# A change to a kernel

A Trainium2 kernel in Tile. Each change is traced through the code before it is run; then its result is given, and at the end why.

## The reference

~~~python
import numpy as np
import jax
import jax.numpy as jnp
def _softmax(x, axis=-1):
    return jax.nn.softmax(x, axis=axis)
def _gelu(x):
    return jax.nn.gelu(x, approximate=True)
def _silu(x):
    return jax.nn.silu(x)
def _sigmoid(x):
    return jax.nn.sigmoid(x)
def _layernorm(x, axis=-1, eps=1e-5):
    m = jnp.mean(x, axis=axis, keepdims=True)
    v = jnp.var(x, axis=axis, keepdims=True)
    return (x - m) / jnp.sqrt(v + eps)
def _scatter_add(tgt, idx, src, axis=0):
    return tgt.at[idx].add(src)
def _segment_sum(src, seg, n):
    return jax.ops.segment_sum(src, seg, n)
kernel_name = 'mk_adj_seq_d1_adj_256_870abe'
def setup_inputs(seed: int = 0):
    np.random.seed(seed)
    _w = jnp.asarray
    def _rec_inputs():
        import jax
        import jax.numpy as jnp
        _gk = jax.random.key(seed)
        x = -9.806e-05 + 1 * jax.random.normal(jax.random.fold_in(_gk, 1), (16, 1024, 256), jnp.float32)
        _a = jax.random.bernoulli(jax.random.fold_in(_gk, 2), 0.00390625, (1024, 1024))
        _a = jnp.logical_or(_a, jnp.swapaxes(_a, -1, -2))
        _a = jnp.logical_or(_a, jnp.eye(1024, dtype=bool))
        _af = _a.astype(jnp.float32)
        _af = _af * jax.random.uniform(jax.random.fold_in(_gk, 3), (1024, 1024), jnp.float32, 0.05, 0.189921)
        adj = _af
        return x, adj
    x, adj = _rec_inputs()
    def _L0_gnn_setup():
        import jax, jax.numpy as jnp
        import numpy as np
        B, C, D = (16, 128, 256)
        key = jax.random.key(seed)
        ks = jax.random.split(key, 12)
        s = 0.05
        return {'h_t': jax.random.normal(ks[0], (B, C, D), jnp.float32), 'A_a': jax.random.normal(ks[1], (C, C), jnp.float32) * s, 'A_m': jax.random.normal(ks[2], (C, C), jnp.float32) * s, 'W1': jax.random.normal(ks[3], (2 * D, D), jnp.float32) * s, 'b1': jax.random.normal(ks[4], (D,), jnp.float32) * s, 'W2': jax.random.normal(ks[5], (D, 1), jnp.float32) * s, 'b2': jax.random.normal(ks[6], (1,), jnp.float32) * s, 'Wa': jax.random.normal(ks[7], (D, D), jnp.float32) * s, 'ba': jax.random.normal(ks[8], (D,), jnp.float32) * s, 'Wm': jax.random.normal(ks[9], (D, D), jnp.float32) * s, 'bm': jax.random.normal(ks[10], (D,), jnp.float32) * s, 'beta1': jnp.float32(1.0), 'beta2': jnp.float32(1.0), 'beta3': jnp.float32(1.0)}
    _L0_gnn_all = _L0_gnn_setup()
    _L0_gnn_in = {k: v for k, v in _L0_gnn_all.items() if k in ('W1', 'b1', 'W2', 'b2', 'Wa', 'ba', 'Wm', 'bm', 'beta1', 'beta2', 'beta3', )}
    del _L0_gnn_all
    return {
        "x": x,
        "adj": adj,
        "L0_gnn_W1": _L0_gnn_in["W1"],
        "L0_gnn_b1": _L0_gnn_in["b1"],
        "L0_gnn_W2": _L0_gnn_in["W2"],
        "L0_gnn_b2": _L0_gnn_in["b2"],
        "L0_gnn_Wa": _L0_gnn_in["Wa"],
        "L0_gnn_ba": _L0_gnn_in["ba"],
        "L0_gnn_Wm": _L0_gnn_in["Wm"],
        "L0_gnn_bm": _L0_gnn_in["bm"],
        "L0_gnn_beta1": _L0_gnn_in["beta1"],
        "L0_gnn_beta2": _L0_gnn_in["beta2"],
        "L0_gnn_beta3": _L0_gnn_in["beta3"],
    }
def reference(x, adj, L0_gnn_W1, L0_gnn_b1, L0_gnn_W2, L0_gnn_b2, L0_gnn_Wa, L0_gnn_ba, L0_gnn_Wm, L0_gnn_bm, L0_gnn_beta1, L0_gnn_beta2, L0_gnn_beta3):
    import jax
    import jax.numpy as jnp
    def _L0_gnn_ref(h_t, A_a, A_m, W1, b1, W2, b2, Wa, ba, Wm, bm, beta1, beta2, beta3):
        import jax, jax.numpy as jnp
        import numpy as np
        B, C, D = (16, 128, 256)
        d = h_t.shape[-1]
        pre_u = jnp.einsum('bud,dk->buk', h_t, W1[:d])
        pre_v = jnp.einsum('bvd,dk->bvk', h_t, W1[d:])
        hidden = jax.nn.relu(pre_u[:, :, None, :] + pre_v[:, None, :, :] + b1)
        S = jax.nn.sigmoid(jnp.einsum('buvk,ko->buvo', hidden, W2)[..., 0] + b2[0])
        a_t = jnp.einsum('buv,bud->bvd', S * A_a, h_t)
        m_t = jnp.einsum('uv,bud->bvd', A_m, h_t) * h_t
        z_t = beta1 * h_t + beta2 * (jnp.einsum('bvd,de->bve', a_t, Wa) + ba) + beta3 * (jnp.einsum('bvd,de->bve', m_t, Wm) + bm)
        return z_t
    x = _L0_gnn_ref(x, adj, adj, L0_gnn_W1, L0_gnn_b1, L0_gnn_W2, L0_gnn_b2, L0_gnn_Wa, L0_gnn_ba, L0_gnn_Wm, L0_gnn_bm, L0_gnn_beta1, L0_gnn_beta2, L0_gnn_beta3)
    return x
~~~

## The kernel

This version passes the check below.

~~~python
from contextlib import ExitStack
import concourse.bass as bass
import concourse.tile as tile
from concourse import bass_isa, mybir
from concourse._compat import with_exitstack
FP = mybir.dt.float32
FR = mybir.dt.float32r
I32 = mybir.dt.int32
AF = mybir.ActivationFunctionType
ALU = mybir.AluOpType
AX = mybir.AxisListType
P = 128
@with_exitstack
def kernel_body(
    ctx: ExitStack,
    tc: tile.TileContext,
    x: bass.AP,
    xT: bass.AP,
    adj: bass.AP,
    adjT: bass.AP,
    W1: bass.AP,
    b1: bass.AP,
    W2: bass.AP,
    b2: bass.AP,
    Wa: bass.AP,
    ba: bass.AP,
    Wm: bass.AP,
    bm: bass.AP,
    beta1: bass.AP,
    beta2: bass.AP,
    beta3: bass.AP,
    out: bass.AP,
):
    nc = tc.nc
    B, N, D = x.shape
    NT = N // P
    DC = D // P
    GB = 4
    NG = B // GB
    GD = GB * D
    W = 64
    NW = P // W
    TW = 5
    E = TW * P
    S = 24
    U = W // 2
    V = 16
    FROM = [0, 11, 24, 37, 48]
    NEW = [0] + [v + V for v in FROM[:-1]]
    RC = 4 + S
    BIG = float(N * N)
    assert D == 256 and DC == 2 and NW == 2 and S % 8 == 0 and FROM[-1] + V == W and len(FROM) == TW
    const = ctx.enter_context(tc.tile_pool(name="const", bufs=1))
    dram = ctx.enter_context(tc.tile_pool(name="dram", bufs=1, space=bass.MemoryType.DRAM))
    table = [dram.tile([N, 2 * GD], FP, name=f"table{g}") for g in range(NG)]
    adj_flat = adjT.rearrange("v (u one) -> (v u) one", one=1)
    x_rows = x.rearrange("b n d -> n b d")
    xT_rows = xT.rearrange("b (c p) n -> p (b c) n", p=P)
    def load_rows(src, n, name, engine=nc.scalar, at_=None):
        t = const.tile([P, n], FP, name=name) if at_ is None else at_
        engine.dma_start(t, bass.AP(tensor=src.tensor, offset=src.offset, ap=[[0, P], [1, n]]))
        return t
    def load_weights(src, name, engine=nc.scalar):
        t = const.tile([P, DC, D], FP, name=name)
        engine.dma_start(t, src.rearrange("(c p) k -> p c k", p=P))
        return t
    w_u = load_weights(W1[0:D], "w_u")
    def fixed(shape, name, dt=FP):
        return const.tile(shape, dt, name=name)
    ones = fixed([P, 2], "ones")
    nc.vector.memset(ones[:, 0:1], 1.0)
    nc.vector.memset(ones[:, 1:2], -1.0)
    nc.scalar.activation(fixed([P, 2], "gated"), ones, AF.Sigmoid)
    ukey = fixed([P, N], "ukey")
    nc.vector.tensor_tensor_scan(ukey, ones[:, 0:1].to_broadcast([P, N]), ones[:, 1:2].to_broadcast([P, N]),
                                 float(N + 1), ALU.mult, ALU.add)
    upto = fixed([P, E], "upto")
    nc.vector.tensor_scalar(upto, ukey[:, :E], -1.0, float(N), ALU.mult, ALU.add)
    rows32 = fixed([P, 32], "rows32")
    nc.vector.transpose(rows32, upto[:, :32])
    row = rows32[:, 0:1]
    for q in range(1, P // 32):
        sl = slice(32 * q, 32 * q + 32)
        nc.vector.tensor_scalar(row[sl], row[sl], float(32 * q), None, ALU.add)
    sides = fixed([P, NW], "sides")
    nc.vector.tensor_scalar(sides[:, 0:1], row, float(W), None, ALU.is_lt)
    nc.vector.tensor_scalar(sides[:, 1:2], row, float(W), None, ALU.is_ge)
    late = sides[:, 1:2]
    inw = fixed([P, 1], "inw")
    nc.vector.scalar_tensor_tensor(inw, late, -float(W), row, ALU.mult, ALU.add)
    bounds = fixed([P, 2, TW], "bounds")
    for j in range(TW):
        nc.gpsimd.memset(bounds[:, 0, j:j + 1], float(NEW[j]))
        nc.gpsimd.memset(bounds[:, 1, j:j + 1], float(FROM[j]))
    reached = fixed([P, TW], "reached")
    nc.vector.tensor_scalar(reached, bounds[:, 0, :], inw, None, ALU.is_le)
    start_ = fixed([P, TW], "start_")
    nc.vector.tensor_scalar(start_, upto[:, :TW], float(P), BIG, ALU.mult, ALU.add)
    nc.vector.tensor_tensor(start_, start_, reached, ALU.mult)
    nc.vector.tensor_scalar(start_, start_, -BIG, None, ALU.add)
    until = fixed([P, 1], "until")
    nc.vector.tensor_scalar(bounds[:, 1, :], bounds[:, 1, :], inw, None, ALU.is_le, ALU.add, accum_out=until)
    nc.vector.tensor_scalar(until, until, float(P), None, ALU.mult)
    place = fixed([P, TW, V], "place")
    for j in range(TW):
        nc.gpsimd.tensor_copy(place[:, j, :], upto[:, FROM[j]:FROM[j] + V])
    ident = fixed([P, P], "ident")
    nc.vector.tensor_scalar(ident, upto[:, :P], row, None, ALU.is_equal)
    slot, nth = fixed([P, E], "slot"), upto[:, :S]
    known = fixed([P, 3], "known")
    nc.vector.tensor_scalar(known[:, 0:1], row, float(N), -BIG, ALU.mult, ALU.add)
    nc.gpsimd.tensor_copy(known[:, 1:2], inw)
    nc.gpsimd.memset(known[:, 2:3], float(N + 1))
    for j in range(TW):
        for half in range(2):
            nc.gpsimd.tensor_copy(
                slot[:, j * P + half * W:j * P + half * W + W].rearrange("p (e f g) -> p e f g", e=2, f=8),
                upto[:, j * P:(j + 1) * P].rearrange("p (e g half f) -> p half e f g", e=2, g=4, half=2)[:, half ^ j % 2])
    spot = fixed([P, 2], "spot")
    before = fixed([P, P], "before")
    for j in range(2):
        nc.vector.scalar_tensor_tensor(before, slot[:, j * P:(j + 1) * P], float(-j * P), ident, ALU.add, ALU.mult,
                                       accum_out=spot[:, j:j + 1])
    nc.vector.tensor_scalar(before, upto[:, :P], row, None, ALU.is_gt)
    nc.vector.tensor_scalar(before[:, W:], before[:, W:], late, None, ALU.mult)
    slot_of = fixed([P, NW, TW], "slot_of")
    for j in range(2):
        nc.vector.tensor_scalar(slot_of[:, 0, j::2], upto[:, j:TW:2], float(P), spot[:, j:j + 1], ALU.mult, ALU.add)
    nc.vector.tensor_copy(slot_of[:, 1, :], slot_of[:, 0, :])
    nc.gpsimd.tensor_scalar(slot, slot, 0.5, None, ALU.add)
    unit = fixed([P, P], "unit", FR)
    nc.vector.tensor_scalar(unit, upto[:, :P], 0.0, None, ALU.is_ge)
    edge = fixed([P, 1], "edge")
    nc.vector.tensor_scalar(edge, inw, 0.0, None, ALU.is_equal)
    def spread(parts, v):
        nc.vector.tensor_copy(parts, v)
        nc.vector.tensor_tensor(parts[W:], v[W:], parts[W:].bitcast(FP), ALU.subtract)
        nc.vector.tensor_scalar(parts, parts.bitcast(FP), edge, None, ALU.mult)
    b1_p = fixed([P, D], "b1_p", FR)
    bias_p = fixed([P, D], "bias_p", FR)
    uidx = const.tile([P, NT * NW, TW], I32, name="uidx")
    vidx = const.tile([P, NT * NW, TW], I32, name="vidx")
    val = const.tile([P, NT * NW, TW], FP, name="val")
    onehot = const.tile([P, NT * NW, TW, V], mybir.dt.bfloat16, name="onehot")
    whose = const.tile([P, NT * NW, E], mybir.dt.uint8, name="whose")
    thr = const.tile([P, NT], FP, name="thr")
    rest = const.tile([P, NT], FP, name="rest")
    taken = const.tile([P, NT], FP, name="taken")
    nc.gpsimd.memset(val, 0.0)
    turns = const.tile([P, NT + 1], I32, name="turns")
    main = ctx.enter_context(ExitStack())
    gat = main.enter_context(tc.tile_pool(name="gat", bufs=1))
    one = main.enter_context(tc.tile_pool(name="one", bufs=1))
    big = main.enter_context(tc.tile_pool(name="big", bufs=2))
    hts = main.enter_context(tc.tile_pool(name="hts", bufs=1))
    wk = main.enter_context(tc.tile_pool(name="wk", bufs=3))
    lst = ExitStack()
    lists_done = lst.close
    lst = lst.enter_context(tc.tile_pool(name="lst", bufs=1))
    psc = main.enter_context(tc.tile_pool(name="psc", bufs=2, space=bass.MemoryType.PSUM))
    psa = main.enter_context(tc.tile_pool(name="psa", bufs=1, space=bass.MemoryType.PSUM))
    psm = main.enter_context(tc.tile_pool(name="psm", bufs=3, space=bass.MemoryType.PSUM))
    def small(name):
        return psm.tile([P, 512], FP, name="misc")
    def aside(vt):
        return psc.tile([P, GD], FP, name="pc") if vt < EARLY - 1 else small("pl")
    NF = 8
    at_slot, free = {}, list(range(NF))
    EARLY = 4
    fetched = []
    for i in range(NF):
        fetched.append(gat.tile([P, 2 * GD], FP, name=f"fetched{i}"))
    for unset in (fetched[NF - 3][:, :GD], fetched[NF - 2], fetched[NF - 1][:, GD:]):
        nc.gpsimd.memset(unset, 0.0)
    Rs = [lst.tile([P, RC], FP, name=f"R{i}") for i in range(EARLY)]
    for R in Rs:
        nc.gpsimd.tensor_copy(R[:, 1:4], known)
    def lists(vt):
        key = fetched[vt + 1][:, :N] if vt < EARLY else lst.tile([P, N], FP, name="key", bufs=1)
        nc.sync.dma_start(key, adjT[vt * P:(vt + 1) * P, :])
        yield "load"
        R = Rs[vt % EARLY]
        top = R[:, 4:]
        unread = whose[:, vt * NW:(vt + 1) * NW, :].rearrange("p w e -> p (w e)")[:, :N]
        for c in range(0, N, N if vt < EARLY else N // 2):
            c = slice(c, c + (N if vt < EARLY else N // 2))
            nc.vector.scalar_tensor_tensor(key[:, c], key[:, c], 0.0, ukey[:, c], ALU.not_equal, ALU.mult)
            yield "op"
        yield "slot"
        nc.scalar.activation(unread, key, AF.Sign, accum_out=rest[:, vt:vt + 1])
        yield "cut"
        cand = lst.tile([P, N // P, 8], FP, name="cand", bufs=2)
        for c in range(N // P):
            nc.vector.max(cand[:, c, :], key[:, c * P:(c + 1) * P])
            if c < N // P - 1:
                yield "op"
        yield "cut"
        cut = lst.tile([P, 1], FP, name="cut", bufs=2)
        nc.vector.tensor_reduce(cut, cand[:, :, 7], AX.X, ALU.max)
        yield "op"
        keys = cand.rearrange("p c e -> p (c e)")
        nc.vector.scalar_tensor_tensor(keys, keys, cut, keys, ALU.is_ge, ALU.mult)
        yield "op"
        for s in range(0, S, 8):
            nc.vector.max(top[:, s:s + 8], keys)
            yield "op"
            if s + 8 < S:
                nc.vector.scalar_tensor_tensor(keys, keys, top[:, s + 7:s + 8], keys, ALU.is_lt, ALU.mult)
                yield "op"
        used = lst.tile([P, S + 1], FP, name="used", bufs=4)
        many = lst.tile([P, 1], FP, name="many", bufs=4)
        nc.vector.tensor_scalar(used[:, :S], top, 0.0, None, ALU.is_gt, ALU.add, accum_out=many)
        yield "op"
        ahead_ = lst.tile([P, TW], FP, name="ahead", bufs=4)
        nc.vector.tensor_scalar(ahead_, reached, many, None, ALU.mult)
        yield "step"
        pw = aside(vt)
        nc.tensor.matmul(pw[:, :TW], before, ahead_, start=True, stop=False)
        nc.tensor.matmul(pw[:, :TW], ident, start_, start=False, stop=True)
        yield "wait"
        first = R[:, 0:1]
        nc.vector.tensor_reduce(first, pw[:, :TW], AX.X, ALU.max)
        yield "op"
        held = taken[:, vt:vt + 1]
        nc.vector.tensor_scalar(held, first, -1.0, until, ALU.mult, ALU.add)
        yield "op"
        nc.vector.tensor_scalar(held, held, 0.0, many, ALU.max, ALU.min)
        yield "op"
        span = lst.tile([P, 2], FP, name="span", bufs=4)
        nc.vector.tensor_scalar(span[:, 0:1], held, 0.5, None, ALU.mult)
        yield "op"
        nc.vector.scalar_tensor_tensor(span[:, 1:2], held, -0.5, first, ALU.mult, ALU.subtract)
        yield "cut"
        nc.vector.scalar_tensor_tensor(used, upto[:, :S + 1], held, R[:, 3:], ALU.is_equal, ALU.mult,
                                       accum_out=thr[:, vt:vt + 1])
        yield "op"
        RR = lst.tile([P, NW, RC], FP, name="RR", bufs=2)
        nc.vector.tensor_tensor(RR, R.unsqueeze(1).to_broadcast([P, NW, RC]), sides.unsqueeze(2).to_broadcast([P, NW, RC]),
                                ALU.mult)
        mark = lst.tile([P, E], FP, name="made", bufs=1)
        few = lst.tile([P, E], mybir.dt.uint8, name="few", bufs=2)
        yield "slot"
        nc.scalar.activation(mark, slot, AF.Abs, bias=span[:, 1:2])
        nc.scalar.activation(mark, mark, AF.Sign, bias=span[:, 0:1], scale=-1.0)
        nc.scalar.activation(mark, mark, AF.Relu)
        yield "step"
        nc.scalar.copy(few, mark)
        for w in range(NW):
            for h in range(2):
                nc.sync.dma_start(whose[h * W:(h + 1) * W, vt * NW + w, :], few[w * W:(w + 1) * W])
        pe = aside(vt)
        for j in range(TW):
            nc.tensor.matmul(pe[:, j * NW * RC:(j + 1) * NW * RC], mark[:, j * P:(j + 1) * P],
                             RR.rearrange("p w r -> p (w r)"), start=True, stop=True)
        M = NW * TW
        L = lst.tile([P, M, RC], FP, name="L", bufs=2)
        nc.scalar.copy(L.rearrange("p (w j) r -> p w j r", w=NW),
                       pe[:, :M * RC].rearrange("p (j w r) -> p w j r", w=NW, r=RC))
        yield "wait"
        s_of = lst.tile([P, M], FP, name="s_of", bufs=2)
        nc.vector.tensor_tensor(s_of, slot_of.rearrange("p w j -> p (w j)"), L[:, :, 0], ALU.subtract)
        yield "op"
        eq = lst.tile([P, M, S], FP, name="eq", bufs=1)
        nc.vector.tensor_tensor(eq, nth.unsqueeze(1).to_broadcast([P, M, S]),
                                s_of.unsqueeze(2).to_broadcast([P, M, S]), ALU.is_equal)
        yield "op"
        nc.vector.tensor_tensor(eq, eq, L[:, :, 4:], ALU.mult)
        yield "op"
        k_of = lst.tile([P, M], FP, name="k_of", bufs=2)
        nc.vector.tensor_reduce(k_of, eq, AX.X, ALU.add)
        yield "op"
        sl = slice(vt * NW, (vt + 1) * NW)
        nc.vector.tensor_scalar(uidx[:, sl].rearrange("p w j -> p (w j)"), k_of, -1.0, float(N), ALU.mult, ALU.add)
        yield "op"
        nc.vector.tensor_tensor(k_of, L[:, :, 1], k_of, ALU.subtract)
        yield "op"
        nc.vector.tensor_scalar(vidx[:, sl].rearrange("p w j -> p (w j)"), k_of, BIG + N + vt * P * N, None, ALU.add)
        yield "op"
        wanted.extend((i, j) for i in range(vt * NW, (vt + 1) * NW) for j in range(TW))
        yield "cut"
        col = L.rearrange("p (w j) r -> p w j r", w=NW)
        nc.vector.tensor_tensor(
            onehot[:, sl], place.unsqueeze(1).to_broadcast([P, NW, TW, V]),
            col[:, :, :, 2:3].to_broadcast([P, NW, TW, V]), ALU.is_equal)
    wanted = []
    def fetch_val(n):
        for i, j in wanted[:n]:
            nc.gpsimd.indirect_dma_start(
                out=val[:, i, j:j + 1], out_offset=None, in_=adj_flat,
                in_offset=bass.IndirectOffsetOnAxis(ap=vidx[:, i, j:j + 1], axis=0),
                bounds_check=N * N - 1, oob_is_err=False)
        del wanted[:n]
    longest = const.tile([P, NT], FP, name="longest")
    def count_rest():
        most = const.tile([P, 1], FP, name="most")
        nc.vector.tensor_reduce(most, longest, AX.X, ALU.max)
        nc.vector.tensor_copy(turns[:, :NT], longest)
        nc.vector.tensor_copy(turns[:, NT:], most)
    due = {}
    def after(step, f):
        due.setdefault(step, []).append(f)
    FIRST = 6
    order = [(g, vt) for some in (range(FIRST), range(FIRST, NT)) for g in range(2) for vt in some]
    again = [(g, vt) for g in range(2) for vt in range(FIRST, NT)]
    order += [(g, vt) for g in range(2, NG) for vt in range(NT)]
    hTs = {}
    NH = NT + 2
    def hT_places(pool, n, first=0):
        return [pool.tile([P, GB, DC, P], FP, name=f"hT{first + i}") for i in range(n)]
    wide = hts.tile([P, GB, DC, N], FP, name="wide")
    hT_free = hT_places(hts, NH - NT)
    flat = list(hT_free)
    def drop_hT(k, step=None):
        t = hTs.pop(k)
        if step is None:
            hT_free.append(t)
        else:
            after(step, lambda: hT_free.append(t))
    def load_hT(k, engine=nc.sync):
        g, nt = k
        hTs[k] = hT_free.pop(0)
        engine.dma_start(hTs[k].rearrange("p b c n -> p (b c) n"),
                         xT_rows[:, g * GB * DC:(g + 1) * GB * DC, nt * P:(nt + 1) * P])
    def copy_h(k, engine=nc.scalar):
        g, nt = k
        engine.dma_start(table[g][nt * P:(nt + 1) * P, GD:].rearrange("n (b d) -> n b d", b=GB),
                            x_rows[nt * P:(nt + 1) * P, g * GB:(g + 1) * GB, :])
    def half_product(p, hT, wt, h, begun):
        for bb in range(2):
            for i in range(DC):
                nc.tensor.matmul(p[:, bb * D:(bb + 1) * D], hT[:, 2 * h + bb, i, :], wt[:, i, :],
                                 start=(i == 0 and not begun), stop=(i == DC - 1), skip_group_check=begun)
    def add_row(p, parts):
        nc.tensor.matmul(p, unit, parts.unsqueeze(1).to_broadcast([P, 2, D]),
                         start=True, stop=False, skip_group_check=True)
    behind = []
    def copied(step, t, p):
        if ROOM <= step < BS * T - 4 and step % T in BEHIND or step == BS * T - 7:
            behind.append((t, p))
        else:
            nc.scalar.copy(t, p)
    def rows(k, tab=None):
        g, nt = k
        for h in range(2):
            step = yield
            c = slice(2 * h * D, (2 * h + 2) * D)
            p = small("p")
            half_product(p, hTs[k], w_u, h, False)
            t = big.tile([P, 2 * D], FP, name=f"tab{h}") if tab is None else tab[:, c]
            copied(step, t, p)
            if h == 1 and k in again:
                drop_hT(k, step + 1 if tab is None else None)
            if tab is None:
                after(step + 1, lambda t=t, c=c: nc.sync.dma_start(table[g][nt * P:(nt + 1) * P, c], t))
        if tab is not None:
            after(step + 1, lambda: nc.sync.dma_start(table[g][nt * P:(nt + 1) * P, :GD], tab))
    cuts = {}
    def halves(k):
        X = cuts[k] = [big.tile([P, GD], FR, name="X", bufs=3)]
        if k >= APART:
            for h in range(2):
                step = yield
                c = slice(2 * h * D, (2 * h + 2) * D)
                p = small("p")
                add_row(p, b1_p)
                half_product(p, hTs[order[k]], w_v, h, True)
                nc.scalar.copy(X[0][:, c], p)
                step = yield
                nc.tensor.matmul(p, minus[0], X[0][:, c], start=False, stop=True, skip_group_check=True)
                if h == 0:
                    X.append(big.tile([P, GD], FR, name="X", bufs=3))
                copied(step, X[1][W:, c], X[0][W:, c].bitcast(FP))
                for w in range(NW):
                    copied(step, X[w][(1 - w) * W:(2 - w) * W, c], p[w * W:(w + 1) * W])
            return
        low = one.tile([P, GD], FP, name="low")
        for h in range(2):
            step = yield
            c = slice(2 * h * D, (2 * h + 2) * D)
            p = small("p")
            add_row(p, b1_p)
            half_product(p, hTs[order[k]], w_v, h, True)
            nc.scalar.copy(X[0][:, c], p)
            nc.scalar.copy(low[:, c], p)
        after(step + (2 if k else 1), lambda: nc.vector.tensor_tensor(low, low, X[0].bitcast(FP), ALU.subtract))
        step = yield
        X.append(big.tile([P, GD], FR, name="X", bufs=3))
        copied(step, X[1][W:], X[0][W:].bitcast(FP))
        for w in range(NW):
            step = yield
            copied(step, X[w][(1 - w) * W:(2 - w) * W], low[w * W:(w + 1) * W])
    engines = mybir.EngineType
    main.enter_context(tc.manual_schedule(
        engines={engines.PE, engines.DVE, engines.Activation, engines.Pool, engines.SP}))
    def do(step):
        for f in due.pop(step, ()):
            f()
    def go(gen, step):
        try:
            gen.send(step)
        except StopIteration:
            pass
    T = TW * NW
    BS = NG * NT
    EVS = 3
    ROOM, MORE, LISTS, AHEAD = 10, 3, 110, 14
    BEHIND = (5, 6, 7, 8)
    APART, minus = 24, []
    def where(n):
        k, s = divmod(n, T)
        w, j = divmod(s, TW)
        return k, *order[k], w, j
    def fetch(n):
        k, g, vt, w, j = where(n)
        at_slot[n] = free.pop(0)
        nc.gpsimd.indirect_dma_start(
            out=fetched[at_slot[n]], out_offset=None, in_=table[g],
            in_offset=bass.IndirectOffsetOnAxis(ap=uidx[:, vt * NW + w, j:j + 1], axis=0),
            bounds_check=N - 1, oob_is_err=False)
    def whole(pieces):
        return (said for said in pieces if said not in ("op", "slot"))
    made = [whole(lists(vt)) if vt < EARLY else lists(vt) for vt in range(NT)]
    turn = [(g, vt) for g in range(2) for vt in (*range(FIRST, NT), *range(FIRST))]
    tabs = [fetched[0][:, :GD], fetched[NF - 1][:, :GD], *(f[:, GD:] for f in fetched)]
    for nt in range(NT):
        hTs[0, nt] = wide[:, :, :, nt * P:(nt + 1) * P]
    for b in range(GB):
        nc.sync.dma_start(wide[:, b], xT_rows[:, b * DC:(b + 1) * DC, :])
        for vt in ((), (0, 1), (2,), (3,))[b]:
            next(made[vt])
    w_v = load_weights(W1[D:2 * D], "w_v", nc.sync)
    spare_ = hT_free.pop()
    spare = spare_.rearrange("p b c n -> p b (c n)")
    b1_b = load_rows(b1, D, "b1_b", nc.sync, spare[:, 0])
    w2_b = load_rows(W2, D, "w2_b", nc.sync)
    b2_b = load_rows(b2, 1, "b2_b", nc.sync)
    COPIES = 4
    for i in range(COPIES):
        copy_h(turn[i], nc.sync)
    script = ("r r 0 0", "r r 1 0 0", "r r 1", "r 0 0", "r r 1", "0 2 r 1", "0 0 r r", "1 2 r 1", "v r r 2", "r 1 3",
              "h 2 1 1", "h 2 2 3", "f 2 2 2 k w h h h", "m 3 w 3 3 3 s")
    begun_rows = {}
    marks, pcs, accs, evs, hbs, LTs, lefts = {}, {}, {}, {}, {}, {}, {}
    def load_mark(q):
        marks[q] = big.tile([P, E], FR, name="mark")
        nc.scalar.copy(marks[q], whose[:, order[q // NW][1] * NW + q % NW, :])
    def warm(times):
        acc = psa.tile([P, 2, D], FP, name="acc")
        for i in range(times):
            nc.tensor.matmul(acc, unit, b1_p.unsqueeze(1).to_broadcast([P, 2, D]), start=True, stop=True)
    def scale_bias():
        nc.vector.tensor_scalar(ba_b, ba_b, be2, None, ALU.mult)
        nc.vector.scalar_tensor_tensor(bias, bias, be3, ba_b, ALU.mult, ALU.add)
        spread(bias_p, bias)
        nc.vector.tensor_scalar(ba_c, ba_c, be2, None, ALU.mult)
        nc.vector.scalar_tensor_tensor(bias_c, bias_c, be3, ba_c, ALU.mult, ALU.add)
        hT_free.append(spare_)
    m = 0
    piece = None
    parts = halves(0)
    for t, turns_ in enumerate(script):
        step = t - 100
        do(step)
        for c in turns_.split():
            if c == "r":
                k = turn[m % NT]
                if m < NT:
                    begun_rows[k] = rows(k, tabs[m])
                    next(begun_rows[k])
                go(begun_rows[k], step)
                if m > NT and m - NT + COPIES <= NT:
                    copy_h(turn[m - NT + COPIES - 1], nc.sync)
                m += 1
            elif c == "h":
                go(parts, step)
            elif c == "v":
                fetch_val(3)
                spread(b1_p, b1_b)
                next(parts)
            elif c == "f":
                for n in range(NF):
                    fetch(n)
                    if n > 2:
                        fetch_val(1)
                bias = load_rows(bm, D, "bias", nc.sync, spare[:, 1])
                ba_b = load_rows(ba, D, "ba_b", nc.sync, spare[:, 2])
                bias_c, ba_c = fixed([P, DC], "bias_c"), fixed([P, DC], "ba_c")
                nc.sync.dma_start(bias_c, bm.rearrange("(c p) -> p c", p=P))
                nc.sync.dma_start(ba_c, ba.rearrange("(c p) -> p c", p=P))
                be1 = load_rows(beta1, 1, "be1", nc.sync)
                be2 = load_rows(beta2, 1, "be2", nc.sync)
                be3 = load_rows(beta3, 1, "be3", nc.sync)
            elif c == "k":
                load_hT(turn[NT])
            elif c == "s":
                scale_bias()
            elif c == "m":
                load_mark(0)
            elif c == "w":
                warm(6)
            else:
                next(made[int(c)], None)
    do(len(script) - 100)
    def scale_weights():
        nc.scalar.activation(w_a, w_a, AF.Copy, scale=be2)
        nc.scalar.activation(w_m, w_m, AF.Copy, scale=be3)
    def expand(n):
        k, g, vt, w, j = where(n)
        pcs[n] = psc.tile([P, GD], FP, name="pc")
        for h in range(2):
            c = slice(2 * h * D, (2 * h + 2) * D)
            nc.tensor.matmul(pcs[n][:, c], marks[n // TW][:, j * P:(j + 1) * P], cuts[k][w][:, c],
                             start=True, stop=True)
    def left_adj(n):
        k, g, vt, w, j = where(n)
        i = vt * NW + w
        lefts[n] = wk.tile([P, 2 * GB - 1, V], FP, name="left", bufs=5)
        nc.scalar.activation(lefts[n][:, 1::GB, :],
                             onehot[:, vt * NW + w, j, :].unsqueeze(1).to_broadcast([P, GB // 2, V]),
                             AF.Copy, scale=val[:, vt * NW + w, j:j + 1])
    running = []
    def piece_of(r, n):
        said = next(r[0], None)
        if said is None:
            running.remove(r)
        else:
            r[1:] = said not in ("slot", "step"), n + {"load": 8, "wait": 2, "slot": 1, "step": 1}.get(said, 0)
    def fill(n, gap=True):
        for r in running:
            if r[1] == gap and r[2] <= n:
                piece_of(r, n)
                break
    def add(n):
        t = fetched[at_slot[n]][:, :GD]
        nc.vector.tensor_tensor(t, t, pcs.pop(n), ALU.add)
    def gate(n):
        t = fetched[at_slot[n]][:, :GD].rearrange("p (b d) -> p b d", b=GB)
        sc = wk.tile([P, GB], FP, name="sc")
        for b in range(GB):
            fill(n)
            nc.vector.scalar_tensor_tensor(t[:, b, :], t[:, b, :], 0.0, w2_b,
                                           ALU.max, ALU.mult, accum_out=sc[:, b:b + 1])
        gt = wk.tile([P, GB], FP, name="gt")
        nc.scalar.activation(gt, sc, AF.Sigmoid, bias=b2_b)
        if n + 1 < total:
            left_adj(n + 1)
        for b in range(GB):
            nc.scalar.activation(lefts[n][:, 2 * b, :], lefts[n][:, 1 + b // 2 * GB, :],
                                 AF.Copy, scale=gt[:, b:b + 1])
    def aggregate(n):
        left, f = lefts.pop(n), fetched[at_slot[n]]
        i, r = divmod(n, 2)
        if r == 0:
            accs[i] = psa.tile([P, 2, D], FP, name="acc")
        for b in range(GB):
            nc.tensor.matmul(accs[i][b * 2 * V:(b + 1) * 2 * V, r, :],
                             left[:, 2 * b - b % 2:2 * b - b % 2 + 2].rearrange("p k v -> p (k v)"),
                             f[:, GD + b * D:GD + (b + 1) * D], start=(r == 0), stop=True, skip_group_check=True)
    def pair_end(i):
        evs[i] = one.tile([P, 2, D], FP, name=f"ev{i % EVS}")
        nc.scalar.copy(evs[i], accs.pop(i))
    def turn_over(k, w, q, step):
        if w == 0 and q == 0:
            LTs[k] = one.tile([P, GB, 2, DC, P], FP, name="LT")
        LT = LTs[k]
        apart = k == BS - 1 and w == NW - 1
        n = k * T + w * TW
        def turn(c, of, v0, v1):
            pt = small("pt").rearrange("p (k v) -> p k v", v=W)
            for j in of:
                i, r = divmod(n + j, 2)
                nc.tensor.matmul(pt[:, :, FROM[j]:FROM[j] + V], evs[i][:, r, c * P:(c + 1) * P], ident,
                                 is_transpose=True, start=(j == of[0]), stop=True, skip_group_check=True)
            copied(step, LT[:, :, :, c, w * W + v0:w * W + v1].rearrange("p b k v -> p (b k) v"), pt[:, :, v0:v1])
        if apart:
            of = [j for j, v in enumerate(FROM) if v < (q + 1) * U and v + V > q * U]
            for c in range(DC):
                turn(c, of, q * U, (q + 1) * U)
            v = slice(w * W + q * U, w * W + (q + 1) * U)
        else:
            turn(q, range(TW), 0, W)
            if not q:
                return
            v = slice(w * W, (w + 1) * W)
        def times_h():
            m = LT.rearrange("p (b two) k c n -> p b (two k c) n", two=2)[:, :, DC:3 * DC, v]
            h = hTs[order[k]].rearrange("p (b two) c n -> p b (two c) n", two=2)[:, :, :, v]
            nc.vector.tensor_tensor(m, m, h, ALU.mult)
            if apart and q == 1:
                drop_hT(order[k])
        after(step + (1 if k == BS - 1 or w else 2), times_h)
    def block_end(k):
        g, vt = order[k]
        LT, hT = LTs[k], hTs[order[k]]
        def scale_h():
            for e in range(DC):
                nc.scalar.activation(hT[:, :, e, :], hT[:, :, e, :], AF.Identity, scale=be1, bias=bias_c[:, e:e + 1])
        def turned_h(pz, h):
            for bb in range(2):
                for e in range(DC):
                    nc.tensor.matmul(pz[:, bb * D + e * P:bb * D + (e + 1) * P], hT[:, 2 * h + bb, e, :], ident,
                                     is_transpose=True, start=False, stop=True, skip_group_check=True)
        step = yield
        if k < BS - 2:
            scale_h()
        for h in range(2):
            for i, wt in ((1, w_a), (0, w_m)):
                step = yield
                if k == BS - 2 and h == i == 0:
                    scale_h()
                if i:
                    pz = small("pz")
                elif k < BS - 2:
                    turned_h(pz, h)
                for bb in range(2):
                    for c in range(DC):
                        nc.tensor.matmul(pz[:, bb * D:(bb + 1) * D], LT[:, 2 * h + bb, i if bb else 1 - i, c, :], wt[:, c, :],
                                         start=(i == 1 and bb == 0 and c == 0), stop=True, skip_group_check=True)
            if k == BS - 2:
                turned_h(pz, h)
            o = big.tile([P, 2, D], FP, name="z", bufs=4)
            copied(step, o.rearrange("p b d -> p (b d)"), pz)
            b = g * GB + 2 * h
            after(step + 1, lambda o=o, b=b: nc.sync.dma_start(
                out[b:b + 2, vt * P:(vt + 1) * P, :].rearrange("b p d -> p b d"), o))
        del LTs[k]
        drop_hT(order[k], step + 1)
    tails = [(0, W, 0), (0, W, 1), (W, U, 2), (W + U, U, 3)]
    def tail_rows(t, v, m, f):
        g, vt = order[BS - 1]
        for i in range(P // m):
            b = g * GB + i + (f * P // m if m == W else 0)
            yield hbs[BS - 1][i * m:(i + 1) * m, f, :], t[b, vt * P + v:vt * P + v + m, :]
    pzs = []
    def with_bias(p, parts):
        nc.tensor.matmul(p, unit, bias_p.unsqueeze(1).to_broadcast([P, 2, D]), start=True, stop=False, skip_group_check=True)
        pzs.extend(p[:, i * 2 * D // parts:] for i in range(parts))
    def tail(parts, step):
        LT, hb = LTs[BS - 1], hbs[BS - 1]
        v, m, f = parts[0]
        c = P // m
        n = len(parts) * D
        pz = pzs.pop(0)
        for i, wt in ((1, w_a), (0, w_m)):
            for r in range(len(parts)):
                for d in range(DC):
                    for b in range(c):
                        bb = r * c + b
                        nc.tensor.matmul(pz[b * m:(b + 1) * m, r * D:(r + 1) * D], LT[:, bb, i if bb % 2 else 1 - i, d, v:v + m],
                                         wt[:, d, :], start=False, stop=(i == 0 and d == DC - 1), skip_group_check=True)
            if i:
                step = yield
        def add():
            z = hb[:, f:f + len(parts), :]
            nc.vector.scalar_tensor_tensor(z, z, be1, pz[:, :n].rearrange("p (r d) -> p r d", d=D), ALU.mult, ALU.add)
            for part in parts:
                for i, (z, o) in enumerate(tail_rows(out, *part)):
                    (nc.scalar if i % 2 else nc.sync).dma_start(o, z)
        after(step + 1, add)
    advance = {0: (3,), 2: (3,), 4: (3,)}
    start_list = dict(zip((7, 14, 44, 82), range(EARLY, NT)))
    at, pending = {}, []
    def plan(blocks, ns):
        for k, pieces in zip(blocks, ns):
            pending.append((pieces[0], k))
            at.update((n, k) for n in pieces)
    plan(turn[NT:], ((4, 6), (9, 11), (13, 18), (19, 21), (23, 28), (29, 31), (33, 38), (39, 41)))
    for g, first in ((2, 60), (3, 140)):
        plan([(g, vt) for vt in range(NT)], ((first + 9 + 10 * i, first + 14 + 10 * i) for i in range(NT)))
    pending.extend((order.index(k) * T - T + 1, k) for k in again)
    pending.sort()
    ending = parts = piece = last = None
    def made_rows(n):
        nonlocal piece, last
        while pending and (pending[0][1] in hTs or hT_free and pending[0][0] - (AHEAD if n >= T else 6) <= n):
            k = pending.pop(0)[1]
            if k not in hTs:
                load_hT(k, nc.sync)
        if n in at:
            if at[n] != last:
                last = at[n]
                copy_h(last, nc.sync)
                piece = rows(last)
                next(piece)
            go(piece, n)
    def products(n, k, s):
        nonlocal ending, parts
        made_rows(n)
        if n < ROOM and s in (7, 8):
            turn_over(k, 0, s - 7, n)
        if k + 1 < BS and s in ((0, 1, 2, 5) if k + 1 >= APART else (0, 2, 5, 6, 7) if n >= ROOM else (0, 2, 3, 5, 6)):
            if s == 0:
                parts = halves(k + 1)
                next(parts)
            go(parts, n)
        if s == 8 and n >= ROOM:
            for q in range(2):
                turn_over(k, 0, q, n)
        early = 2 * (k == BS - 1)
        if s + early in (4, 5, 6, 7) and k:
            if s + early == 4:
                ending = block_end(k - 1)
                next(ending)
                go(ending, n)
            go(ending, n)
        if s + early // 2 == 2 and k:
            for q in range(2):
                turn_over(k - 1, 1, q, n)
    for n in range(2):
        expand(n)
    left_adj(0)
    total = BS * T
    ahead = NF
    add(0)
    def refill():
        nonlocal ahead
        while free and ahead < total:
            fetch(ahead)
            ahead += 1
    def gather_in(n):
        aggregate(n)
        free.append(at_slot.pop(n))
        refill()
        fetch_val(1 + (n % 3 == 0))
        if n % 2:
            ends.append(n // 2)
    def pair_ends():
        while ends:
            pair_end(ends.pop(0))
    done, ends = 0, []
    def gather_to(last_in):
        nonlocal done
        while done < min(last_in, total):
            gather_in(done)
            done += 1
    for n in range(total - 3):
        k, s = divmod(n, T)
        if n < ROOM:
            gather_to(n - 1)
        pair_ends()
        if n % TW == (n < ROOM) and n // TW + 1 < total // TW:
            load_mark(n // TW + 1)
        expand(n + 2)
        if n >= ROOM:
            fill(n, False)
        products(n, k, s)
        if n >= ROOM and n % 2 == 0:
            gather_to(n)
        add(n + 1)
        gate(n)
        while behind:
            nc.scalar.copy(*behind.pop(0))
        do(n)
        if n == 0:
            for i in advance[0]:
                next(made[i], None)
            load_hT(turn[NT + 1])
            next(made[EARLY])
            w_a, w_m = load_weights(Wa, "w_a", nc.sync), load_weights(Wm, "w_m", nc.sync)
            after(10, scale_weights)
        if n == total - 6:
            hbs[BS - 1] = next(t for t in hT_free if t in flat).rearrange("p b c n -> p b (c n)")
            for v, m, f in tails:
                for h, o in tail_rows(x, v, m, f):
                    nc.sync.dma_start(h, o)
        for i in advance.get(n, ()) if n else ():
            next(made[i], None)
        if n in start_list:
            running.append([made[start_list[n]], True, n])
            piece_of(running[-1], n)
        if n < ROOM:
            fill(n, False)
        if n == LISTS:
            assert not running and all(next(x, None) is None for x in made)
            lists_done()
            more = main.enter_context(tc.tile_pool(name="more", bufs=1))
            flat.extend(hT_places(more, MORE, NH))
            hT_free.extend(flat[-MORE:])
            minus.append(more.tile([P, P], FR, name="minus"))
            nc.vector.tensor_scalar(minus[0], ident, -1.0, None, ALU.mult)
        if n == 120:
            nc.vector.tensor_tensor(rest, rest, taken, ALU.subtract)
            nc.gpsimd.partition_all_reduce(longest, rest, P, bass_isa.ReduceOp.max)
            after(n + 12, count_rest)
    k, n = BS - 1, total - 3
    pair_ends()
    expand(n + 2)
    for q in range(2):
        turn_over(k, 0, q, n - 1)
    gather_to(n)
    add(n + 1)
    gate(n)
    n += 1
    with_bias(small("pz"), 1)
    end = tail(tails[:2], n)
    next(end)
    gather_to(n)
    pair_ends()
    add(n + 1)
    do(n - 1)
    go(end, n)
    with_bias(psc.tile([P, GD], FP, name="pc")[:, :2 * D], 2)
    gate(n)
    do(n)
    n += 1
    gather_to(n)
    gate(n)
    turn_over(k, 1, 0, n - 1)
    gather_to(total)
    pair_ends()
    do(n)
    end = tail(tails[2:3], n)
    next(end)
    turn_over(k, 1, 1, n)
    go(end, n)
    n += 1
    end = tail(tails[3:], n)
    next(end)
    do(n)
    go(end, n)
    do(n + 1)
    assert not due and not hTs and all(next(x, None) is None for x in made)
    main.close()
    any_left = nc.values_load(turns[0:1, NT:NT + 1], min_val=0, max_val=N,
                              skip_runtime_bounds_check_because="a count of at most N")
    with tc.If(any_left > 0):
        with ExitStack() as s2:
            fb = s2.enter_context(tc.tile_pool(name="fb", bufs=1))
            fw = s2.enter_context(tc.tile_pool(name="fw", bufs=2))
            b1_f = load_rows(b1, D, "fb_b1", nc.sync, fb.tile([P, D], FP, name="fb_b1"))
            fps = s2.enter_context(tc.tile_pool(name="fps", bufs=1, space=bass.MemoryType.PSUM))
            for vt in range(NT):
                hb = fb.tile([P, B, D], FP, name="fb_h")
                nc.sync.dma_start(hb, x_rows[vt * P:(vt + 1) * P, :, :])
                pvb = fb.tile([P, B, D], FP, name="fb_pv")
                for b in range(B):
                    hT = fw.tile([P, DC, P], FP, name="fb_hT")
                    nc.sync.dma_start(hT, xT_rows[:, b * DC:(b + 1) * DC, vt * P:(vt + 1) * P])
                    pp = fps.tile([P, D], FP, name="fb_pp")
                    for c in range(DC):
                        nc.tensor.matmul(pp, hT[:, c, :], w_v[:, c, :], start=(c == 0), stop=(c == DC - 1))
                    nc.vector.tensor_tensor(pvb[:, b, :], pp, b1_f, ALU.add)
                adj_b = fb.tile([P, N], FP, name="fb_adj")
                nc.sync.dma_start(adj_b, adjT[vt * P:(vt + 1) * P, :])
                key = fb.tile([P, N], FP, name="fb_key")
                nc.vector.scalar_tensor_tensor(key, adj_b, 0.0, ukey, ALU.not_equal, ALU.mult)
                nc.vector.scalar_tensor_tensor(key, key, thr[:, vt:vt + 1], key, ALU.is_lt, ALU.mult)
                am = fb.tile([P, 2, B, D], FP, name="fb_am")
                nc.vector.memset(am, 0.0)
                f = fb.tile([P, 2 * GD], FP, name="fb_f")
                nc.vector.memset(f, 0.0)
                n_turns = nc.values_load(turns[0:1, vt:vt + 1], min_val=0, max_val=N,
                                         skip_runtime_bounds_check_because="a count of at most N")
                with tc.For_i(0, n_turns, 1):
                    top = fw.tile([P, 8], FP, name="fb_top")
                    nc.vector.max(top, key)
                    idx = fw.tile([P, 1], I32, name="fb_idx")
                    nc.vector.tensor_scalar(idx, top[:, 0:1], -1.0, float(N), ALU.mult, ALU.add)
                    v1 = fw.tile([P, 1], FP, name="fb_val")
                    pick = fw.tile([P, N], FP, name="fb_pick", bufs=1)
                    nc.vector.scalar_tensor_tensor(pick, ukey, top[:, 0:1], adj_b, ALU.is_equal, ALU.mult,
                                                   accum_out=v1)
                    nc.vector.scalar_tensor_tensor(key, key, top[:, 0:1], key, ALU.is_lt, ALU.mult)
                    for g in range(NG):
                        nc.gpsimd.indirect_dma_start(
                            out=f, out_offset=None, in_=table[g],
                            in_offset=bass.IndirectOffsetOnAxis(ap=idx, axis=0),
                            bounds_check=N - 1, oob_is_err=False)
                        sc = fw.tile([P, GB], FP, name="fb_sc")
                        for b in range(GB):
                            hid = fw.tile([P, D], FP, name="fb_hid")
                            nc.vector.tensor_tensor(hid, f[:, b * D:(b + 1) * D], pvb[:, g * GB + b, :], ALU.add)
                            nc.vector.scalar_tensor_tensor(hid, hid, 0.0, w2_b, ALU.max, ALU.mult,
                                                           accum_out=sc[:, b:b + 1])
                        wt = fw.tile([P, GB], FP, name="fb_wt")
                        nc.scalar.activation(wt, sc, AF.Sigmoid, bias=b2_b)
                        nc.vector.tensor_scalar(wt, wt, v1, None, ALU.mult)
                        for b in range(GB):
                            hu = f[:, GD + b * D:GD + (b + 1) * D]
                            gb = g * GB + b
                            nc.vector.scalar_tensor_tensor(am[:, 0, gb, :], hu, v1, am[:, 0, gb, :],
                                                           ALU.mult, ALU.add)
                            nc.vector.scalar_tensor_tensor(am[:, 1, gb, :], hu, wt[:, b:b + 1], am[:, 1, gb, :],
                                                           ALU.mult, ALU.add)
                nc.vector.tensor_tensor(am[:, 0], am[:, 0], hb, ALU.mult)
                ob = out[:, vt * P:(vt + 1) * P, :].rearrange("b p d -> p b d")
                nc.sync.dma_start(hb, ob)
                for b in range(B):
                    pt = fps.tile([P, 2, DC, P], FP, name="fb_pt")
                    lt = fw.tile([P, 2, DC, P], FP, name="fb_lt")
                    for k in range(2):
                        for c in range(DC):
                            nc.tensor.transpose(pt[:, k, c, :], am[:, k, b, c * P:(c + 1) * P], ident)
                    nc.vector.tensor_copy(lt, pt)
                    pz = fps.tile([P, D], FP, name="fb_pz")
                    for k, w in enumerate((w_m, w_a)):
                        for c in range(DC):
                            nc.tensor.matmul(pz, lt[:, k, c, :], w[:, c, :],
                                             start=(k == 0 and c == 0), stop=(k == 1 and c == DC - 1))
                    nc.vector.tensor_tensor(hb[:, b, :], pz, hb[:, b, :], ALU.add)
                nc.sync.dma_start(ob, hb)
_W = ["W1", "b1", "W2", "b2", "Wa", "ba", "Wm", "bm", "beta1", "beta2", "beta3"]
_OUTS = [((16, 1024, 256), "float32")]
def kernel(**inputs):
    import numpy as _np
    import concourse.bacc as _bacc
    import concourse.tile as _tile
    from concourse import mybir as _mybir
    from concourse.bass_utils import run_bass_kernel_spmd as _run
    nc = _bacc.Bacc("TRN2", target_bir_lowering=False, num_devices=1)
    x, adj = _np.asarray(inputs["x"]), _np.asarray(inputs["adj"])
    laid = {"x": x, "xT": x.transpose(0, 2, 1), "adj": adj, "adjT": adj.T}
    for name in _W:
        a = _np.asarray(inputs["L0_gnn_" + name])
        laid[name] = a if name in ("W1", "Wa", "Wm") else a.reshape(-1)
    arrays, args = {}, []
    for name, a in laid.items():
        a = _np.ascontiguousarray(a)
        arrays[f"in_{name}_dram"] = a
        args.append(nc.dram_tensor(f"in_{name}_dram", a.shape, _mybir.dt.from_np(a.dtype), kind="ExternalInput").ap())
    for i, (shape, dtype) in enumerate(_OUTS):
        dt = _mybir.dt.from_np(_np.dtype(dtype))
        args.append(nc.dram_tensor(f"out_{i}_dram", shape, dt, kind="ExternalOutput").ap())
    with _tile.TileContext(nc) as tc:
        kernel_body(tc, *args)
    r = _run(nc, [arrays], core_ids=[0])
    return r.results[0]["out_0_dram"]
~~~

## The check

Each version is built for the chip and then run in the instruction-level simulator with its race detector on. The run must end, and the outputs must be finite and agree with the reference within bounds. A version can fail by a data race, a semaphore race, a deadlock, NaN or inf, wrong values, a read of memory that it has not written, or a refusal by the build. The simulator fills memory that was never written with NaN and refuses most reads of bytes that still belong to an earlier tile. Tile gives a tile its slot at its first write; tiles of one tag take their slots in the order in which the code first writes them, while other ready work may be reordered; a deadlock over slots is found when the kernel is built.

## Change 1, to the kernel above

~~~diff
--- before.py
+++ after.py
@@ -299,10 +299,9 @@
     due = {}
     def after(step, f):
         due.setdefault(step, []).append(f)
-    FIRST = 6
-    order = [(g, vt) for some in (range(FIRST), range(FIRST, NT)) for g in range(2) for vt in some]
-    again = [(g, vt) for g in range(2) for vt in range(FIRST, NT)]
-    order += [(g, vt) for g in range(2, NG) for vt in range(NT)]
+    TWICE = 2
+    order = [(g, vt) for g in range(NG) for vt in range(NT)]
+    again = [(1, vt) for vt in range(NT - TWICE, NT)]
     hTs = {}
     NH = NT + 2
     def hT_places(pool, n, first=0):
@@ -403,7 +402,7 @@
     T = TW * NW
     BS = NG * NT
     EVS = 3
-    ROOM, MORE, LISTS, AHEAD = 10, 3, 110, 14
+    ROOM, MORE, LISTS, AHEAD = 10, 3, 70, 14
     BEHIND = (5, 6, 7, 8)
     APART, minus = 24, []
     def where(n):
@@ -420,7 +419,7 @@
     def whole(pieces):
         return (said for said in pieces if said not in ("op", "slot"))
     made = [whole(lists(vt)) if vt < EARLY else lists(vt) for vt in range(NT)]
-    turn = [(g, vt) for g in range(2) for vt in (*range(FIRST, NT), *range(FIRST))]
+    turn = [(g, vt) for g in range(2) for vt in (*range(NT - TWICE, NT), *range(NT - TWICE))]
     tabs = [fetched[0][:, :GD], fetched[NF - 1][:, :GD], *(f[:, GD:] for f in fetched)]
     for nt in range(NT):
         hTs[0, nt] = wide[:, :, :, nt * P:(nt + 1) * P]
@@ -524,7 +523,7 @@
         if said is None:
             running.remove(r)
         else:
-            r[1:] = said not in ("slot", "step"), n + {"load": 8, "wait": 2, "slot": 1, "step": 1}.get(said, 0)
+            r[1:] = said not in ("slot", "step"), n + {"load": 5, "wait": 2, "slot": 1, "step": 1}.get(said, 0)
     def fill(n, gap=True):
         for r in running:
             if r[1] == gap and r[2] <= n:
@@ -658,13 +657,13 @@
                     (nc.scalar if i % 2 else nc.sync).dma_start(o, z)
         after(step + 1, add)
     advance = {0: (3,), 2: (3,), 4: (3,)}
-    start_list = dict(zip((7, 14, 44, 82), range(EARLY, NT)))
+    start_list = dict(zip((4, 11, 24, 37), range(EARLY, NT)))
     at, pending = {}, []
     def plan(blocks, ns):
         for k, pieces in zip(blocks, ns):
             pending.append((pieces[0], k))
             at.update((n, k) for n in pieces)
-    plan(turn[NT:], ((4, 6), (9, 11), (13, 18), (19, 21), (23, 28), (29, 31), (33, 38), (39, 41)))
+    plan(turn[NT:], ((4, 6), (9, 13), (19, 23), (29, 33), (39, 43), (49, 53), (58, 59), (61, 63)))
     for g, first in ((2, 60), (3, 140)):
         plan([(g, vt) for vt in range(NT)], ((first + 9 + 10 * i, first + 14 + 10 * i) for i in range(NT)))
     pending.extend((order.index(k) * T - T + 1, k) for k in again)
~~~

### Trace

1. The diff, hunk by hunk.
- `order` becomes plain (g, vt) order. `again` shrinks from (0,6),(0,7),(1,6),(1,7) to (1,6),(1,7). This touches the `hTs` places, the table rows and the list deadlines.
- `LISTS` goes 110 → 70: pool `lst` closes and pool `more` opens earlier.
- `turn` is rewritten with `NT - TWICE` = 6.
- The wait after "load" goes 8 → 5 (tag `key`, bufs=1).
- `start_list` goes to 4, 11, 24, 37, and the `plan` of g=1 rows is spread out to step 63. These touch PSUM tag `misc`, table[1], `uidx`, `val`, `whose` and `onehot`.

2. `turn`. `NT - TWICE` = 6 equals the old FIRST, so the list is unchanged: (0,6),(0,7),(0,0)…(0,5),(1,6),(1,7),(1,0)…(1,5). `FIRST` has no other use in the code. The script's 16 `r` entries and its `copy_h` calls stay as they were.

3. Do the hT places run out at the start? `hT_free` holds two; `spare_ = hT_free.pop()` leaves one. (0,6) and (0,7) are no longer dropped by `rows`. Script `k` loads (1,6) and leaves 0; `scale_bias` appends `spare_`, giving 1; at n=0 `load_hT(turn[NT+1])` puts (1,7) there. That DMA overwrites `b1_b`, `bias` and `ba_b`. Their readers are `spread(b1_p, b1_b)` in `v` and `scale_bias` itself, both traced earlier, and the fallback loads its own `b1_f`. Tile orders the write after those reads, and the DVE reads need only loads queued earlier. No pop from an empty list.

4. The places in the main loop. Drops: (1,6) at 7 (rows at 4, 6), (1,7) at 14 (rows at 9, 13). Block k's last `block_end` piece (k up to 29) runs at 10(k+1)+7, so it drops at 18+10k. Loads need a free place and n at least first−14:
- (1,0) at 10, (1,1) at 15, (1,2) at 25, (1,3) at 35, (1,4) at 44, using the drops of 7, 14, 18, 28, 38.
- (1,5) wants 47; its place frees at 48, so it loads at 49; its rows start at 61.
- (2,0) loads at 59 for 69, and (2,1) at 69 for 79.
At 70 three places come from `more`. From there free goes 3, 2 (75), 3 (78) and so on; 115 and 117 take (2,6) and (1,6), 125 and 127 take (2,7) and (1,7), reaching 0; 128 gives 1, 135 takes (3,0), and one drop per block keeps pace. (1,6) is block 14, with `halves` from n=130; (1,7) is block 15, from 140. Both are present. No KeyError.

5. The end. At n=314 only blocks 30 and 31 hold places, so at least three of the five in `flat` are free for `hbs`. Blocks 24–31 are still g=3, so `APART` and `tail_rows` are unaffected.

6. Is table[1] complete before its first gather? `fetch(80)` is issued in `gather_in(72)`, at n≥72. The last g=1 row DMA is at step 64 and the last `copy_h` at 61. Table[2] ends at 145 against `fetch(160)` near 152. The gathers follow the writes in program order, so Tile has the dependency.

7. Do lists 4 to 7 finish in time? After "load" the pieces number 40. A step offers four gap fills in `gate` and one `fill(n, False)`.
- List 4 had its load at n=0. At 4 the first key op runs; 5 reaches "slot"; 6 Sign; 7–8 the maxima; 9–10 the top 24; 11 "step"; 12 `pw`; 14–15 the spans; 16 marks; 17 `pe`; 19–20 `uidx`, `vidx`, `wanted`; 21 ends.
- List 5 loads at 11, resumes at 16, waits behind list 4, Sign at 18, maxima to 22, "step" at 24, `pw` 25, `pe` 30, `uidx` 33, ends 34.
- List 6 loads at 24, Sign 31, `pw` 38, `pe` 43, `uidx` 46, ends 47.
- List 7 loads at 37, Sign 44, maxima to 48, `pw` 51, `pe` 56, `uidx` 59, ends 60.
Deadlines for `uidx`: `fetch(40)`, (50), (60), (70) come at about 32, 42, 52, 64. All hold, the narrowest by about five steps. The assert at 70 sees `running` empty.

8. Do the other list products arrive? `whose` of vt 7 is written at 56 and read by `load_mark(14)` at 65; vt 6 at 43 against 55. `onehot` of vt 7 is written at 60 and read in `left_adj(70)` at 69.

9. Would `val` still be 0 when used? Item m must be fetched before `gate(m-1)`. Eight are fetched in the script, then each gather adds 1, or 2 when its index divides by 3. List 4 raises the supply to 50 at 20, and 50 are fetched by n=32. List 5 is in at 33: 53 at 34, 60 at 40. List 6 at 46: 62 at 48, 70 by 54. List 7 at 59: 72 at 60, 80 at 66. Item 60 is needed at 59 and item 70 at 69. Supplied, so the memset zeros never stand in for an edge.

10. `key` has one slot. List 5's DMA at 11 follows list 4's last max at 8; 24 follows 22; 37 follows 35. The SP queue is never blocked on a later read. The shorter load wait changes when DVE may stall.

11. Can `misc` (bufs=3) cycle? `pw` stays live from 51 to 53; step 52 adds a `halves` tile and two `pt`, whose ACT copies are issued at once. Even if a `pt` had to wait for `pw`, its reader sits in `gate(53)` after `add(54)`, which needs `expand(54)`, queued on PE at the start of step 52, ahead of the `pt`. At 58 one row tile and two `pt` are deferred to `behind`: three tiles, released by ACT copies that need no later PE work. No cycle closes. Steps 13, 23, …, 53 are s=3, where no `halves` or `block_end` tile is allocated.

12. `lists_done()` at 70: the last `lst` use is at step 60, nothing in `due` or `behind` holds an `lst` tile, and `more` has its old size. Its first DMA, (2,2) at 75, waits on the pool's release. No operand, shape or engine is new.

13. Weighing. Riskiest are the gathers of blocks 6 and 7, which read `uidx` far earlier than before; `start_list` with 24 and 37 closes them, writing `uidx` by 46 and 59. The place budget reaches 0 but never pops empty. What remains open is a slot interaction that manual scheduling might expose. The forecast is a pass.

Verdict before the run: it passes the check (chance of passing: 87 in 100).

### Result

The version passed the check. It also gave the right result on a Trainium2 chip.

## Why change 1 passed

A near version produced NaN or inf:

~~~text
NonfiniteError: table1_61 has 4608 nan elements, 1.7578125% of the runs that the gather moves
~~~

From that version to this one:

~~~diff
--- before.py
+++ after.py
@@ -664,5 +664,5 @@
             pending.append((pieces[0], k))
             at.update((n, k) for n in pieces)
-    plan(turn[NT:], ((4, 6), (9, 13), (19, 23), (29, 33), (39, 43), (49, 53), (59, 61), (63, 69)))
+    plan(turn[NT:], ((4, 6), (9, 13), (19, 23), (29, 33), (39, 43), (49, 53), (58, 59), (61, 63)))
     for g, first in ((2, 60), (3, 140)):
         plan([(g, vt) for vt in range(NT)], ((first + 9 + 10 * i, first + 14 + 10 * i) for i in range(NT)))
~~~

The schedule is a dictionary: `at.update((n, k) for n in pieces)` keeps one block per step, and a later `plan` call silently replaces an earlier entry. By the code, the g=2 call starts at `first + 9` = 69. Here the g=1 keys end at 58, 59, 61 and 63, so none collide. Both pieces of (1,5) run, and its last table DMA is traced at step 64, ahead of `fetch(80)`, the first gather of `table[1]`, at 74.

In the near version (1,5) held 63 and 69. The g=2 call then made `at[69]` point to (2,0). `made_rows(69)` started a new `rows` generator, so the second 512-column half of (1,5) was never computed or stored.

The message fits. 4608 is 1.7578125% of 262144 = 128 × 2048, one gather, and 4608 = 9 × 512. That likely means nine gathered rows, each lacking one half. The DRAM was never written, and the simulator fills such memory with NaN. No dependency tracking can order a write that was never issued. The changed tuple `(58, 59), (61, 63)` prevents it.

The other tight margin also holds: list 7 writes `uidx` at about 59, against `fetch(70)` at 64.

The trace in hindsight. The forecast was right. Steps 4 and 6 carried it: places are never popped empty, and table[1] is stored by 64. Step 6 took every listed piece as run; no step tested the `at` keys for a collision with g=2's 69, the one spot where the near version broke. Step 7 is false at "come at about 32, 42, 52, 64": `gather_to(n)` stops below n on even steps, so `fetch(40)`, (50), (60), (70) come at 34, 44, 54, 64. The verdict stands, the narrowest margin still being five. The pass settles the open doubt in step 13 about a slot interaction for this build.

To carry over. When a change moves entries of a step table filled by several `update` calls, check that keys from all calls are distinct, since an overwritten key drops a producer without any error and leaves its buffer unwritten.
